# A change to a kernel

A Trainium2 kernel in raw Bass for eight cores. Each change is traced through the code before it is run; then its result is given, and at the end why.

## The inputs

From the reference program:

~~~python
kernel_name = 'mk_seq_postln_d1_jaxref_1024_9dcb24'
def setup_inputs(seed: int = 0):
    np.random.seed(seed)
    _w = jnp.asarray
    def _L0_attn_setup():
        import jax, jax.numpy as jnp
        import numpy as np
        B, S, D = (4, 2048, 1024)
        key = jax.random.key(seed)
        k1, k2 = jax.random.split(key)
        x = jax.random.normal(k1, (B, S, D), dtype=jnp.float32)
        W = jax.random.normal(k2, (2 * D, D), dtype=jnp.float32) * 0.02
        return {'x': x, 'W': W}
    _L0_attn_in = _L0_attn_setup()
    def _L0_ffn_setup():
        import jax, jax.numpy as jnp
        import numpy as np
        DIM = 1024
        def _reference_tuple_inner(x, W_r, W_k, W_v, mu_r, mu_k):
            B, T, C = x.shape
            x_prev = jnp.concatenate([jnp.zeros((B, 1, C), x.dtype), x[:, :-1, :]], axis=1)
            xr = mu_r * x + (1.0 - mu_r) * x_prev
            xk = mu_k * x + (1.0 - mu_k) * x_prev
            r = jax.nn.sigmoid(jnp.einsum('btc,dc->btd', xr, W_r))
            k = jnp.einsum('btc,dc->btd', xk, W_k)
            k_act = jnp.square(jax.nn.relu(k))
            out = r * jnp.einsum('btc,dc->btd', k_act, W_v)
            new_state = x[:, -1, :]
            return (out, new_state)
        key = jax.random.key(seed)
        ks = jax.random.split(key, 6)
        B, T, C = (8, 2048, DIM)
        x = jax.random.normal(ks[0], (B, T, C), dtype=jnp.float32)
        s = 1.0 / np.sqrt(C)
        W_r = jax.random.uniform(ks[1], (C, C), jnp.float32, -s, s)
        W_k = jax.random.uniform(ks[2], (C, C), jnp.float32, -s, s)
        W_v = jax.random.uniform(ks[3], (C, C), jnp.float32, -s, s)
        mu_r = jax.random.uniform(ks[4], (C,), jnp.float32)
        mu_k = jax.random.uniform(ks[5], (C,), jnp.float32)
        return {'x': x, 'W_r': W_r, 'W_k': W_k, 'W_v': W_v, 'mu_r': mu_r, 'mu_k': mu_k}
    _L0_ffn_in = _L0_ffn_setup()
    _d = {
        "L0_attn_x": _L0_attn_in["x"],
        "L0_attn_W": _L0_attn_in["W"],
        "L0_ffn_W_r": _L0_ffn_in["W_r"],
        "L0_ffn_W_k": _L0_ffn_in["W_k"],
        "L0_ffn_W_v": _L0_ffn_in["W_v"],
        "L0_ffn_mu_r": _L0_ffn_in["mu_r"],
        "L0_ffn_mu_k": _L0_ffn_in["mu_k"],
    }
    _x0 = _d["L0_attn_x"]
    _d["L0_attn_x"] = jax.random.normal(jax.random.fold_in(jax.random.key(seed), 1), (8, 2048, 1024), dtype=_x0.dtype)
    del _x0
    return _d
~~~

## The kernel

This version passes the check below. Parts that the changes do not touch are left out, as marked.

~~~python
import contextlib
import itertools
import numpy as np
import concourse.bass as bass
import concourse.mybir as mybir
from concourse.bass_utils import run_bass_kernel_spmd
F32 = mybir.dt.float32
BF16 = mybir.dt.bfloat16
AF = mybir.ActivationFunctionType
ALU = mybir.AluOpType
AX = mybir.AxisListType
S, D = 2048, 1024
NCH = D // 128
# ... lines 14 to 16 left out
KB = 1024
NST = 5
NROW = 6
STG_B = 513 * 4 + 12
ORDER = [15, 14, 13, 12, 11, 10, 9, 8, 7, 3, 6, 2, 5, 1, 4, 0]
POS = {q: p for p, q in enumerate(ORDER)}
def build_program():
    nc = bass.Bass("TRN2", target_bir_lowering=False)
    def din(name, shape):
        return nc.dram_tensor(name, shape, F32, kind="ExternalInput").ap()
# ... lines 27 to 34 left out
    x1t_d = nc.dram_tensor("x1t", [D, S + 128], F32, kind="Internal").ap()
    wc_d = nc.dram_tensor("wc", [3, 2, 7, 512, 512], BF16, kind="Internal").ap()
    ka_d = nc.dram_tensor("ka", [D, S], F32, kind="Internal").ap()
    r_d = nc.dram_tensor("r", [S, D], F32, kind="Internal").ap()
    def at(name, shape, dt, off):
        return nc.alloc_sbuf_tensor_at(name, shape, dt, offset=BASE + off, align_bytes=4).ap()
    def hilo(name, n, w, off):
        hi = at(name + "H", [128, n * w], BF16, off).rearrange("p (c w) -> p c w", w=w)
        lo = at(name + "L", [128, n * w], BF16, off + 2 * n * w).rearrange("p (c w) -> p c w", w=w)
        return hi, lo
    oA, oB, oC, oD, oE, oF, oG = 0, 32 * KB, 64 * KB, 96 * KB, 128 * KB, 160 * KB, 176 * KB
    oST = 192 * KB
    oX = oST + NST * STG_B
    oM = oX + 4 * KB
# ... lines 49 to 55 left out
    STG = [at(f"STG{i}", [128, 513], F32, oST + i * STG_B) for i in range(NST)]
    PROB = at("PROB", [128, 2048], F32, oD)
    PT = [at(f"PT{i}", [128, 1024], BF16, oD + 8 * KB + i * 2 * KB) for i in range(2)]
    Z = [at(f"Z{i}", [128, 1024], F32, oD + 12 * KB + i * 4 * KB) for i in range(2)]
# ... lines 60 to 65 left out
    def unit_out(u):
        return UO[oC + u % 2 * 14 * KB if u < 5 else oG if u < 7 else oF if u == 7 else oE]
# ... lines 68 to 70 left out
    WA = slots("WA", [oE, oE + 8 * KB, oG + 8 * KB, oF + 8 * KB, oF, oC, oG])
    WB = slots("WB", [oA, oA + 8 * KB, oB + 16 * KB, oA + 24 * KB, oA + 16 * KB, oB, oB + 8 * KB])
    W = [WA, WB, WA]
    AC = [[(seven(f"AC{b}{p}H", 256, o), seven(f"AC{b}{p}L", 256, o + 3584)) for p, o in enumerate(offs)]
          for b, offs in enumerate([[oC + 8 * KB, oC + 15 * KB, oC + 22 * KB, oD + 24 * KB],
                                    [oE + 16 * KB, oE + 23 * KB, oD + 10 * KB, oD + 17 * KB]])]
# ... lines 77 to 83 stand in the diff
    MASK = at("MASK", [128, 128], F32, oM + 512)
    MUR = at("MUR", [128, NCH], F32, oM + 1024)
    MUK = at("MUK", [128, NCH], F32, oM + 1056)
    NEGM = at("NEGM", [128, 1], F32, oM + 1088)
    MX4 = at("MX4", [128, 4], F32, oM + 1104)
# ... lines 89 to 91 left out
    BN = at("BN", [128, 12], F32, oM + 1152)
# ... lines 93 to 95 left out
    NEGH = at("NEGH", [128, 1], F32, oM + 1232)
    CONST0 = nc.alloc_sbuf_tensor_at("CONST0", [128, 1], F32, offset=BASE + oM + 1236, align_bytes=4)
    nc.const_aps.register(F32, 0.0, CONST0.ap())
    NM = [at(f"NM{i}", [128, 1], F32, oM + 1240 + 4 * i) for i in range(2)]
# ... lines 100 to 105 stand in the diff
    def sem(name):
        return stack.enter_context(nc.semaphore(name))
    ld_c = sem("ld_c")
    ld_st = [sem(f"ld_st{i}") for i in range(NST)]
    ld_z, st_x1, st_xt = ([sem(f"{n}{i}") for i in range(2)] for n in ("ld_z", "st_x1", "st_xt"))
# ... lines 111 to 117 stand in the diff
    v_step, v_st, v_p, v_pt = sem("v_step"), sem("v_st"), sem("v_p"), sem("v_pt")
    v_negm, v_z, v_var, v_x1 = sem("v_negm"), sem("v_z"), sem("v_var"), sem("v_x1")
    v_ut, v_w, v_mx, v_ac = sem("v_ut"), sem("v_w"), sem("v_mx"), sem("v_ac")
    v_c = {k: sem(f"v_c{k}") for k in (11, 22, 21, 12)}
# ... lines 122 to 131 stand in the diff
    def ws(d, h, cc, w):
        c = slice(h * 512, (h + 1) * 512)
        return "st", d[cc * 128:(cc + 1) * 128, c], w[0][:, cc, c], w[1][:, cc, c]
    CH = []
    N = {}
    def add(name, items):
        N[name] = (len(CH), len(CH) + len(items))
# ... lines 139 to 160 left out
    add("xq1b", [xs(1, cc, XQ[1]) for cc in range(4, 8)])
    unit(10)
    unit(11)
# ... lines 164 to 169 stand in the diff
    def half(name, a, b):
        return N[name][0] + a, N[name][0] + b
    CASTS = {15: half("xq2", 0, 4), 14: half("xq2", 4, 8), 12: N["xq1a"], 11: N["xq1b"],
# ... lines 173 to 175 left out
    MIXES = {ORDER[8 + x]: x for x in range(4)}
# ... lines 177 to 204 left out
    def tokens(n):
        return (3 - n % 8 // 2) * 512
    PROD = {1: (2, 0), 2: (0, 1), 3: (6, 2), 4: (1, 6), 5: (3, 3), 6: (4, 4), 7: (5, 5)}
# ... lines 208 to 215 stand in the diff
        elif k in (6, 7, 5):
            wait(v_u[{6: 2, 7: 3, 5: 4}[k]], n + 1)
        else:
            wait(v_c[{2: 11, 4: 21, 3: 12}[k]], n + 1)
    def summed(g):
        return 8 * (g // 4) + (3, 4, 7, 8)[g % 4]
    def tp(x):
        return TP[0] if x < 4 else TP[1 + x % 2]
    def su(x):
        return SU[0] if x < 4 else SU[x % 2]
    def pair_free(wait, x):
        if x >= 6:
            wait(v_ac, 2 * (x - 1))
        elif x >= 4:
            wait(pe_pv, first(4) + 2)
        elif x > 0:
            wait(v_ac, 2 * x)
    def sync_program(sy):
        def store_unit(u):
            sy.wait_ge(v_w, u + 1)
            o, p = unit_out(u), u % 4
            for h in range(2):
# ... lines 238 to 257 stand in the diff
                    load(n)
                return
            pair_free(sy.wait_ge, x)
            b, p = x // 4 - 8, x % 4
            t0 = (3 - b) * 512
            for e, c in enumerate((p + 4, p)):
                sy.dma_start(out=tp(x)[:, e * 512:(e + 1) * 512],
                             in_=ka_d[c * 128:(c + 1) * 128, t0:t0 + 512]).then_inc(ld_t[x % 2], 16)
        def store_out(o):
            b, (i, j, u) = o // 8, QUARTERS[o % 8]
            t0 = tokens(2 * b) + i * 256
            if b < 4:
# ... lines 270 to 280 stand in the diff
        def load_rows(g):
            if g >= NROW:
# ... lines 283 to 290 stand in the diff
        def store_rows(g):
            t = row0(g)
            if g < 15:
                sy.wait_ge(a_y, g + 1)
                sy.dma_start(out=y_d[t:t + 128, :], in_=X1[g % NROW]).then_inc(st_y[g % NROW], 16)
                return
            for h in range(2):
                c = slice(h * 512, (h + 1) * 512)
                sy.wait_ge(v_y, h + 1)
                sy.dma_start(out=y_d[t:t + 128, c], in_=X1[g % NROW][:, c]).then_inc(st_y[g % NROW], 16)
        for n in range(12):
            load(n)
        sy.dma_start(out=IDN, in_=ident_d).then_inc(ld_c, 16)
        sy.dma_start(out=MASK, in_=mask_d).then_inc(ld_c, 16)
        sy.dma_start(out=MUR, in_=mur_d).then_inc(ld_c, 16)
        sy.dma_start(out=MUK, in_=muk_d).then_inc(ld_c, 16)
# ... lines 307 to 317 left out
        sy.wait_ge(pe_pv, first(8) + 3)
        load_slot(0, 5, ld_w[0])
        load_unit(2)
        load_unit(3)
        for i in range(2):
            sy.wait_ge(st_xt[i], 16 * (POS[7] + 1))
        load_unit(4)
# ... lines 325 to 380 stand in the diff
            sy.wait_ge(st_y[i], 16 * ((16 - i + NROW - 1) // NROW + (1 if i == 15 % NROW else 0)))
    def gpsimd_program(gp):
        done = [0]
        def step(ins):
            ins.then_inc(g_step, 1)
            done[0] += 1
            gp.wait_ge(g_step, done[0])
        def load_z(q):
            gp.dma_start(out=Z[POS[q] % 2], in_=xtok_d[q * 128:(q + 1) * 128, :]).then_inc(ld_z[POS[q] % 2], 16)
        def rstd(m):
            if 16 <= m < 31:
                gp.wait_ge(a_sq, m - 15)
                if m >= 18:
                    gp.wait_ge(a_y, m - 17)
                step(gp.tensor_scalar(VE[m % 2], SQ[m % 2], 1.0 / D, EPS, op0=ALU.mult, op1=ALU.add))
            else:
                gp.wait_ge(v_var, m + 1 if m < 16 else 17)
            gp.tensor_tensor(RS[m % 2], VE[m % 2], NEGH, op=ALU.pow).then_inc(g_rs, 1)
# ... lines 399 to 411 stand in the diff
            else:
                gp.wait_ge(ld_t[x % 2], 32 * ((x - 32) // 2 + 1))
            if x < 5:
                if x > 0:
                    gp.wait_ge(v_ac, 2 * x)
                else:
                    gp.wait_ge(v_w, 12)
            elif x == 5:
                gp.wait_ge(pe_t, t_p(0, 0) + 1)
            else:
                gp.wait_ge(v_ac, 2 * (x - 1))
            a12, a22, a11, a21 = (tp(x)[:, k * 256:(k + 1) * 256] for k in range(4))
            s1, s2, s3, s4 = (su(x)[:, k * 256:(k + 1) * 256] for k in range(4))
            step(gp.tensor_tensor(s1, a21, a22, op=ALU.add))
            gp.tensor_tensor(s3, a11, a21, op=ALU.subtract)
            step(gp.tensor_tensor(s2, s1, a11, op=ALU.subtract))
            gp.tensor_tensor(s4, a12, s2, op=ALU.subtract).then_inc(g_s, 1)
        adds = [0]
        def residual(b, k):
            i, j, u = QUARTERS[k]
            g = 4 * (b - 8) + 2 * u + 1 - i
            c = slice(j * 512, (j + 1) * 512)
            gp.wait_ge(ld_x1[g % NROW], 16 * (g // NROW + 1))
            adds[0] += 1
            gp.wait_ge(v_rm, adds[0])
            gp.tensor_tensor(X1[g % NROW][:, c], X1[g % NROW][:, c], RR[g % NROW][:, c], op=ALU.add).then_inc(g_add, 1)
# ... lines 438 to 440 left out
        for i in range(2):
            dst = x1t_d[i * 512:(i + 1) * 512, 0:128].rearrange("(c p) s -> p c s", p=128)
            gp.dma_start(out=dst, in_=ZERO.rearrange("p (c s) -> p c s", s=128)).then_inc(st_zero, 16)
        gp.wait_ge(v_init, 1)
        gp.wait_ge(pe_p, 64)
        load_z(15)
        load_z(14)
        for m, q in enumerate(ORDER):
            x = MIXES[after(q)] if after(q) in MIXES else None
# ... lines 450 to 461 stand in the diff
                gp.wait_ge(a_xt, 2 * m + i + 1)
                dst = x1t_d[i * 512:(i + 1) * 512, (q + 1) * 128:(q + 2) * 128].rearrange("(c p) s -> p c s", p=128)
                gp.dma_start(out=dst, in_=XTS[i].rearrange("p (c s) -> p c s", s=128)).then_inc(st_xt[i], 16)
            if m < 14:
                gp.wait_ge(st_x1[m % 2], 16 * (m // 2 + 1))
# ... lines 467 to 510 stand in the diff
        def triple(out, a, b, at_first, at_last):
            te.matmul(out, a[0], b[0], start=at_first, stop=False)
            te.matmul(out, a[0], b[1], start=False, stop=False)
            return te.matmul(out, a[1], b[0], start=False, stop=at_last)
        def staged(n):
            te.wait_ge(v_st, plain(n))
        for cc in range(NCH):
# ... lines 518 to 596 left out
        def product(n, k):
            s, u, b = stage(n), n % 2, n // 2
            m, w = PROD[k]
            turn = 7 * n + ORDER_P.index(k)
            ps = bank(n, k)
            if k == 1 and n in (0, 8, 16):
                te.wait_ge(ld_w[s], 32 * (5 if s == 0 else 7))
            elif k == 6 and u == 0:
                te.wait_ge(v_ac, 8 * b + 8)
            elif k == 4 and n == 0:
                te.wait_ge(ld_wg, 32 * 2)
            if turn < 4:
# ... lines 609 to 616 stand in the diff
                    if k in (1, 2) and u == 0 and t == 0:
                        te.wait_ge(v_ac, 8 * b + 2 * p + 1)
                    if s == 0:
# ... lines 620 to 676 left out
    def vector_program(ve):
        done = [0]
        def step(ins):
            ins.then_inc(v_step, 1)
            done[0] += 1
            ve.wait_ge(v_step, done[0])
        def minus(out, high, full):
            return ve.scalar_tensor_tensor(out, high, -1.0, full, op0=ALU.mult, op1=ALU.add)
        def low_st(a, b):
# ... lines 686 to 692 stand in the diff
                ve.wait_ge(a_p, 4 * ss + j + 1)
                ps = PS[(ss % 2) * 4 + j]
                if kind == "K":
                    minus(K[tt][1][:, 4 * h + j, :], K[tt][0][:, 4 * h + j, :], ps).then_inc(v_p, 1)
                else:
                    c = slice(h * 512, (h + 1) * 512)
                    minus(V[tt][1][:, j, c], V[tt][0][:, j, c], ps).then_inc(v_p, 1)
        def flat(t, a, b):
# ... lines 701 to 712 stand in the diff
                ve.wait_ge(st_zero, 32)
            step(ve.tensor_tensor(UT[:, 0:512], b12, b11, op=ALU.subtract))
            ve.tensor_tensor(UT[:, 512:1024], b22, UT[:, 0:512], op=ALU.subtract).then_inc(v_ut, 1)
            for m, f in enumerate((b11, b21, b22)):
                ve.wait_ge(a_w, 5 * u + m + 1)
                minus(ol[:, m, :], oh[:, m, :], f)
            ve.wait_ge(v_ut, 2 * u + 1)
            ve.wait_ge(a_w, 5 * u + 4)
            step(minus(flat(ol, 3, 5), flat(oh, 3, 5), UT))
        def weight_2(u):
            b11, b12, b21, b22, oh, ol = unit_parts(u)
# ... lines 724 to 779 left out
        def variance(m, src, eps):
            for h in range(2):
                st = ve.bn_stats(BN[:, 6 * h:6 * h + 6], src[:, h * 512:(h + 1) * 512])
# ... lines 783 to 785 left out
        def normal(m, buf):
            ve.wait_ge(g_rs, m + 1)
            return ve.tensor_scalar(buf, buf, MV[m % 2][:, 0:1], RS[m % 2],
                                    op0=ALU.subtract, op1=ALU.mult)
        def attn_rows(q):
            m = POS[q]
            ve.wait_ge(ld_z[m % 2], 16 * (m // 2 + 1))
            ve.wait_ge(pe_pv, first(q) + G(q))
            z = Z[m % 2]
            ve.scalar_tensor_tensor(z[:, 0:512], PS[6], RZ[m % 2], z[:, 0:512],
                                    op0=ALU.mult, op1=ALU.add)
            ve.scalar_tensor_tensor(z[:, 512:1024], PS[7], RZ[m % 2], z[:, 512:1024],
                                    op0=ALU.mult, op1=ALU.add).then_inc(v_z, 1)
        def attn_stats(q):
# ... lines 800 to 811 stand in the diff
            ve.wait_ge(a_ac, 2 * x + 1)
            minus(flat(lo, 0, 3), flat(hi, 0, 3), tp(x)[:, 0:768]).then_inc(v_ac, 1)
# ... lines 814 to 819 stand in the diff
        for q in ORDER:
            prev, nxt = before(q), after(q)
            if prev is not None:
                attn_rows(prev)
# ... lines 824 to 850 left out
        def add_up(out, a, ps, count):
            ve.tensor_tensor(out, a, ps, op=ALU.add).then_inc(count, 1)
        def u2(n):
            ve.wait_ge(pe_m[6], n + 1)
            ve.wait_ge(a_u1, n + 1)
            if n > 0:
                ve.wait_ge(v_c[12], n)
            add_up(SN[1], SN[0], bank(n, 6), v_u[2])
        def u3(n):
            ve.wait_ge(pe_m[7], n + 1)
            ve.wait_ge(v_u[2], n + 1)
            if n > 0:
                ve.wait_ge(v_c[21], n)
            add_up(SN[2], SN[1], bank(n, 7), v_u[3])
        def u4(n):
            ve.wait_ge(v_u[3], n + 1)
            add_up(SN[1], SN[1], bank(n, 5), v_u[4])
        def quarter(b, k):
            i, j, u = QUARTERS[k]
            n, s, o = 2 * b + u, b // 4, 8 * b + k
# ... lines 871 to 974 stand in the diff
        quarter(11, 7)
        ve.wait_ge(ld_x1[15 % NROW], 16 * (15 // NROW + 1))
        ve.wait_ge(v_rm, 32)
        step(ve.tensor_tensor(x1[:, 512:1024], x1[:, 512:1024], rr[:, 512:1024], op=ALU.add))
        step(ve.bn_stats(BN[:, 6:12], x1[:, 512:1024]))
        step(ve.bn_aggr(MV[1], BN))
        ve.wait_ge(g_rs, 30)
        ve.tensor_scalar_add(VE[1], MV[1][:, 1:2], EPS).then_inc(v_var, 1)
        ve.wait_ge(g_rs, 32)
        for h in range(2):
            part = x1[:, h * 512:(h + 1) * 512]
            ve.tensor_scalar(part, part, MV[1][:, 0:1], RS[1], op0=ALU.subtract, op1=ALU.mult).then_inc(v_y, 1)
# ... lines 987 to 994 stand in the diff
                sc.wait_ge(pe_p, 4 * ss + j + 1)
                ps = PS[(ss % 2) * 4 + j]
                if kind == "K":
                    sc.copy(K[tt][0][:, 4 * h + j, :], ps).then_inc(a_p, 1)
                else:
                    sc.copy(V[tt][0][:, j, h * 512:(h + 1) * 512], ps).then_inc(a_p, 1)
        def flat(t, a, b):
            return t[:, a:b, :].rearrange("p m w -> p (m w)")
        def weight_unit(u):
            n = N[f"u{u}"][0]
            oh = unit_out(u)[0]
            if u == 8:
                sc.wait_ge(pe_s, first(12) + 4)
            elif u > 8 or u == 6:
                sc.wait_ge(st_w, 32 * u)
# ... lines 1010 to 1017 stand in the diff
        sc.wait_ge(v_init, 1)
        sc.copy(SM[0], NEGH)
# ... lines 1020 to 1060 left out
        def high_p_t(q, g):
            k, w = first(q) + g, wid(q, g)
            sc.wait_ge(pe_t, t_p(q, g) + 1)
            if k >= 2:
                sc.wait_ge(pe_pv, k - 1)
            sc.copy(PT[k % 2][:, 0:w], PS[4 + t_p(q, g) % 2][:, 0:w]).then_inc(a_pt, 1)
        def rows_t(q):
            for i in range(2):
                sc.wait_ge(pe_t, t_x(q, i) + 1)
# ... lines 1070 to 1075 stand in the diff
                sc.wait_ge(pe_pv, first(8) + 3)
            elif x == 4:
                sc.wait_ge(pe_s, 40)
            elif x == 6:
                sc.wait_ge(pe_pv, 40)
                for i in range(2):
                    sc.wait_ge(st_x1[i], 16 * 8)
                    sc.wait_ge(st_xt[i], 16 * 16)
            elif b >= 2 and p == 0:
                sc.wait_ge(pe_m[3], 2 * b - 2)
            if x < 32:
                sc.wait_ge(v_mx, 2 * x + 2)
            else:
                sc.wait_ge(ld_t[x % 2], 32 * ((x - 32) // 2 + 1))
            sc.copy(flat(AC[b % 2][p][0], 0, 3), tp(x)[:, 0:768]).then_inc(a_ac, 1)
        def high_sums(x):
            sc.wait_ge(g_s, x + 1)
            sc.copy(flat(AC[x // 4 % 2][x % 4][0], 3, 7), su(x)).then_inc(a_ac, 1)
# ... lines 1094 to 1099 stand in the diff
            prev, nxt = before(q), after(q)
            high_p_t(q, 0)
            if G(q) > 1:
# ... lines 1103 to 1105 left out
            if q == 8:
                sc.wait_ge(pe_s, first(8) + 3)
# ... lines 1108 to 1120 left out
            if prev is not None and q > 0:
                rows_t(prev)
            if q == 12:
                sc.wait_ge(pe_s, first(12) + 4)
# ... lines 1125 to 1131 stand in the diff
                sc.wait_ge(v_u[2], n)
            sc.copy(SN[0], bank(n, 1)).then_inc(a_u1, 1)
        def finish(b, k):
# ... lines 1135 to 1141 stand in the diff
                sc.activation(out=t, in_=t, func=AF.Square).then_inc(a_ka, 1)
            elif b < 8:
                sc.activation(out=t, in_=t, func=AF.Sigmoid).then_inc(a_sig, 1)
        def stats(m):
            g = m - 16
            x1 = X1[g % NROW]
            sc.wait_ge(g_add, summed(g))
            if g >= 2:
                sc.wait_ge(g_nb, g - 1)
            sc.activation(out=x1, in_=x1, func=AF.Identity, accum_out=SM[m % 2]).then_inc(a_sm, 1)
            sc.wait_ge(a_sm, g + 1)
            sc.activation(out=NM[m % 2], in_=SM[m % 2], func=AF.Identity, scale=-1.0 / D).then_inc(a_nm, 1)
            sc.wait_ge(a_nm, g + 1)
            sc.activation(out=RR[g % NROW], in_=x1, func=AF.Square, bias=NM[m % 2],
                          accum_out=SQ[m % 2]).then_inc(a_sq, 1)
        def rows(m):
            x1 = X1[(m - 16) % NROW]
# ... lines 1159 to 1198 stand in the diff
        blk.sync(sync_program)
        blk.gpsimd(gpsimd_program)
        blk.tensor(tensor_program)
# ... lines 1202 to 1223 left out
~~~

## The check

Each version is built for the chip and then run in the instruction-level simulator with its race detector on. The run must end, and the outputs must be finite and agree with the reference within bounds. A version can fail by a data race, a semaphore race, a deadlock, NaN or inf, wrong values, a read of memory that it has not written, or a refusal by the build. The simulator fills memory that was never written with NaN and refuses most reads of bytes that still belong to an earlier tile. The race detector takes semaphore waits and drains, with what follows from them, as order. Queue order serves between TensorE's matmuls and transposes, except in the row-tile case below; on another engine it does not order a compute instruction's write after an earlier compute instruction's read, whatever the distance. It also counts as data races, when nothing orders them, two engines on one PSUM bank and 32-partition quadrant, reads included; two matmuls from different row tiles of one tiling mode into one bank and quadrant; and two Pool instructions in which different Q7 cores both read or both write the same 16 partitions, the cores being counted from each operand's start partition. A wait on an engine's compute instruction covers its earlier compute instructions. Most reads of SBUF or PSUM bytes last written under another tensor's name are refused, padding included.

## Change 1, to the kernel above

~~~diff
--- before.py
+++ after.py
@@ -77,7 +77,7 @@
     TP = [at(f"TP{i}", [128, 1024], F32, o) for i, o in enumerate([oD + 4 * KB, oB + 24 * KB, oB + 28 * KB])]
     SU = [at(f"SU{i}", [128, 1024], F32, o) for i, o in enumerate([oX, oD])]
     SN = [at(f"SN{i}", [128, 512], F32, o) for i, o in enumerate([oE + 30 * KB, oC + 29 * KB, oD + 4 * KB])]
-    OUT = [at(f"OUT{i}", [128, 512], F32, o) for i, o in enumerate([oD + 6 * KB, oD + 8 * KB])]
+    OUT = [at(f"OUT{i}", [128, 512], F32, o) for i, o in enumerate([oD + 6 * KB, oD + 8 * KB, oST + 4 * STG_B])]
     RR = [at(f"RR{i}", [128, 1024], F32, oA + o * KB) for i, o in enumerate([0, 4, 24, 28, 8, 12])]
     X1 = [at(f"X1_{i}", [128, 1024], F32, o * KB) for i, o in enumerate([16, 20, 32, 36, 40, 44])]
     IDN = at("IDN", [128, 128], F32, oM)
@@ -100,6 +100,8 @@
     NB = [at(f"NB{i}", [128, 1], F32, oM + 1248 + 4 * i) for i in range(2)]
     SM = [at(f"SM{i}", [128, 1], F32, oM + 1256 + 4 * i) for i in range(2)]
     SQ = [at(f"SQ{i}", [128, 1], F32, oM + 1264 + 4 * i) for i in range(2)]
+    MUR1 = at("MUR1", [128, NCH], F32, oM + 1272)
+    MUK1 = at("MUK1", [128, NCH], F32, oM + 1304)
     ZERO = at("ZERO", [128, 512], F32, oX)
     PS = [nc.alloc_psum_tensor(f"ps{i}", [128, 512], F32).ap() for i in range(8)]
     stack = contextlib.ExitStack()
@@ -111,7 +113,8 @@
     st_zero, st_w = sem("st_zero"), sem("st_w")
     ld_w = [sem(f"ld_w{i}") for i in range(3)]
     ld_wg = sem("ld_wg")
-    ld_t, st_o = ([sem(f"{n}{i}") for i in range(2)] for n in ("ld_t", "st_o"))
+    ld_t = [sem(f"ld_t{i}") for i in range(2)]
+    st_o = [sem(f"st_o{i}") for i in range(3)]
     ld_r, ld_x1, st_y = ([sem(f"{n}{i}") for i in range(NROW)] for n in ("ld_r", "ld_x1", "st_y"))
     pe_p, pe_s, pe_t, pe_pv = sem("pe_p"), sem("pe_s"), sem("pe_t"), sem("pe_pv")
     pe_m = {m: sem(f"pe_m{m}") for m in range(1, 8)}
@@ -122,10 +125,10 @@
     v_u = {k: sem(f"v_u{k}") for k in (2, 3, 4)}
     v_rm, v_y, v_init = sem("v_rm"), sem("v_y"), sem("v_init")
     a_st, a_p, a_pt, a_exp, a_xt = sem("a_st"), sem("a_p"), sem("a_pt"), sem("a_exp"), sem("a_xt")
-    a_w, a_ac, a_u1, a_y = sem("a_w"), sem("a_ac"), sem("a_u1"), sem("a_y")
+    a_w, a_mx, a_ac, a_u1, a_y = sem("a_w"), sem("a_mx"), sem("a_ac"), sem("a_u1"), sem("a_y")
     a_re, a_ka, a_sig = sem("a_re"), sem("a_ka"), sem("a_sig")
     a_sm, a_nm, a_sq = sem("a_sm"), sem("a_nm"), sem("a_sq")
-    g_rs, g_nb, g_d, g_s, g_add = sem("g_rs"), sem("g_nb"), sem("g_d"), sem("g_s"), sem("g_add")
+    g_rs, g_nb, g_s, g_add = sem("g_rs"), sem("g_nb"), sem("g_s"), sem("g_add")
     g_step, g_zero = sem("g_step"), sem("g_zero")
     def xs(tt, cc, x):
         return "st", x0_d[cc * 128:(cc + 1) * 128, tt * 512:(tt + 1) * 512], x[0][:, cc, :], x[1][:, cc, :]
@@ -164,6 +167,15 @@
     add("xq0", [xs(0, cc, XQ[0]) for cc in range(NCH)])
     for x in range(32):
         mixed(x)
+    PLACE, NTH, OLD, last = [], [], [], {}
+    for n in range(len(CH)):
+        i = n % NST if n < N["m0"][0] else (n - N["m0"][0]) % 4
+        PLACE.append(i)
+        OLD.append(last.get(i))
+        NTH.append(1 if OLD[n] is None else NTH[OLD[n]] + 1)
+        last[i] = n
+    def landed(wait, n):
+        wait(ld_st[PLACE[n]], 16 * NTH[n])
     n_plain = list(itertools.accumulate(1 if c[0] == "st" else 0 for c in CH))
     def plain(n):
         return n_plain[n]
@@ -208,8 +220,13 @@
     ORDER_P = (1, 2, 6, 7, 5, 4, 3)
     QUARTERS = [(i, j, u) for u in range(2) for i, j in ((0, 0), (1, 1), (1, 0), (0, 1))]
     BANKS = (0, 1, 2, 3, 6, 7)
+    BANKS8 = (4, 5, 2, 3, 6, 7, 0, 1)
     def bank(n, k):
-        return PS[BANKS[(7 * n + ORDER_P.index(k)) % 6]]
+        t = 7 * n + ORDER_P.index(k)
+        return PS[BANKS[t % 6] if t < 14 else BANKS8[(t - 14) % 8]]
+    def kept(wait, n):
+        for i in range(3):
+            wait(st_o[i], 16 * ((n - i + 2) // 3))
     def product_read(wait, n, k):
         if k == 1:
             wait(a_u1, n + 1)
@@ -238,20 +255,22 @@
                 dst = wc_d[u // 4, h, :, p * 128:(p + 1) * 128, :].rearrange("m p w -> p m w")
                 sy.dma_start(out=dst, in_=o[h]).then_inc(st_w, 16)
         def load(n):
-            if n >= NST:
-                old = CH[n - NST]
+            if OLD[n] is not None:
+                old = CH[OLD[n]]
                 if old[0] == "st":
-                    sy.wait_ge(v_st, plain(n - NST))
+                    sy.wait_ge(v_st, plain(OLD[n]))
                 elif old[0] == "m":
                     sy.wait_ge(v_mx, old[2] + 1)
-                elif n - NST == N[f"u{old[2]}"][0]:
+                elif OLD[n] == N[f"u{old[2]}"][0]:
                     store_unit(old[2])
-            dst = STG[n % NST] if CH[n][0] == "m" else STG[n % NST][:, 0:512]
-            sy.dma_start(out=dst, in_=CH[n][1]).then_inc(ld_st[n % NST], 16)
+            dst = STG[PLACE[n]] if CH[n][0] == "m" else STG[PLACE[n]][:, 0:512]
+            sy.dma_start(out=dst, in_=CH[n][1]).then_inc(ld_st[PLACE[n]], 16)
+        def load_half(s, m, h, done):
+            src = wc_d[s, h, m, :, :].rearrange("(c p) w -> p c w", p=128)
+            sy.dma_start(out=W[s][m][:, h], in_=src).then_inc(done, 16)
         def load_slot(s, m, done):
-            src = wc_d[s, :, m, :, :].rearrange("h (c p) w -> p h c w", p=128)
             for h in range(2):
-                sy.dma_start(out=W[s][m][:, h], in_=src[:, h]).then_inc(done, 16)
+                load_half(s, m, h, done)
         def load_unit(x):
             if x < 32:
                 for n in range(*N[f"m{x}"]):
@@ -270,11 +289,11 @@
                 sy.wait_ge(a_ka, o + 1)
                 r0 = j * 512 + u * 256
                 dst = ka_d[r0:r0 + 256, t0:t0 + 256].rearrange("(t p) s -> p t s", p=128)
-                sy.dma_start(out=dst, in_=OUT[o % 2].rearrange("p (t s) -> p t s", s=256)).then_inc(st_o[o % 2], 16)
+                sy.dma_start(out=dst, in_=OUT[o % 3].rearrange("p (t s) -> p t s", s=256)).then_inc(st_o[o % 3], 16)
             else:
                 sy.wait_ge(a_sig, o - 32 + 1)
                 dst = r_d[t0 + u * 128:t0 + u * 128 + 128, j * 512:(j + 1) * 512]
-                sy.dma_start(out=dst, in_=OUT[o % 2]).then_inc(st_o[o % 2], 16)
+                sy.dma_start(out=dst, in_=OUT[o % 3]).then_inc(st_o[o % 3], 16)
         def row0(g):
             n, i = 16 + g // 2, 1 - g % 2
             return tokens(n) + i * 256 + n % 2 * 128
@@ -283,8 +302,7 @@
                 sy.wait_ge(st_y[g % NROW], 16 * (g // NROW))
             else:
                 sy.wait_ge(pe_m[(6, 7, 4)[g // 2]], 16)
-            for i in range(2):
-                sy.wait_ge(st_o[i], 16 * (16 + 4 * (g // 4 + 1)))
+            kept(sy.wait_ge, 40 + g // 4 * 8)
             t = row0(g)
             sy.dma_start(out=RR[g % NROW], in_=r_d[t:t + 128, :]).then_inc(ld_r[g % NROW], 16)
             sy.dma_start(out=X1[g % NROW], in_=x1_d[t:t + 128, :]).then_inc(ld_x1[g % NROW], 16)
@@ -325,56 +343,51 @@
         sy.wait_ge(pe_s, first(4) + 2)
         for m in (6, 2):
             load_slot(0, m, ld_wg)
-        load_unit(5)
+        for x in (5, 6, 7):
+            load_unit(x)
         for b in range(12):
             s = b // 4
-            x = 4 * b + 4
-            def ahead(j):
-                if x + j + 2 < 48:
-                    if x + j + 2 == 8:
-                        for i in range(2):
-                            sy.wait_ge(st_xt[i], 16 * 16)
-                    if x + j + 2 == 32:
-                        for i in range(2):
-                            sy.wait_ge(st_o[i], 16 * 16)
-                    load_unit(x + j + 2)
-            if s < 2:
-                ahead(0)
-                store_out(8 * b)
-                ahead(1)
-                store_out(8 * b + 1)
-                store_out(8 * b + 2)
-                ahead(2)
-                store_out(8 * b + 3)
-                ahead(3)
-                for j in range(4, 8):
-                    store_out(8 * b + j)
-                    if b == 7 and j < 7:
-                        load_rows(2 * j - 8)
-                        load_rows(2 * j - 7)
-                if b == 0:
-                    sy.wait_ge(pe_pv, 40)
-                    sy.wait_ge(pe_s, 40)
-                if b == 4:
-                    sy.wait_ge(pe_m[3], 8)
-                for m in ((0, 1, 4), (5, 3), (6, 2), ())[b % 4]:
-                    load_slot(s + 1, m, ld_w[s + 1])
-            else:
-                ahead(0)
-                if b > 8:
-                    store_rows(4 * (b - 8) - 2)
-                    store_rows(4 * (b - 8) - 1)
-                ahead(1)
-                ahead(2)
-                if 8 < b < 11:
-                    load_rows(4 * (b - 8) + 4)
-                    load_rows(4 * (b - 8) + 5)
-                ahead(3)
-                store_rows(4 * (b - 8))
-                store_rows(4 * (b - 8) + 1)
-                if b < 11:
-                    load_rows(4 * (b - 8) + 6)
-                    load_rows(4 * (b - 8) + 7)
+            for u in range(2):
+                y, t = 4 * b + 4 + 2 * u, 2 * (b - 8) + u
+                def refill(y):
+                    x = y + 4 if y + 4 < 32 else y + 2
+                    if 32 <= x < 48 or y + 4 < 32:
+                        if x == 8:
+                            for i in range(2):
+                                sy.wait_ge(st_xt[i], 16 * 16)
+                        if x == 32:
+                            kept(sy.wait_ge, 32)
+                        load_unit(x)
+                def store(k):
+                    store_out(8 * b + k)
+                    if k in (0, 2, 3, 5, 6) and b % 4 < 3:
+                        i = 5 * (b % 4) + (0, 2, 3, 5, 6).index(k)
+                        if i == 0 and b == 0:
+                            sy.wait_ge(pe_pv, 40)
+                            sy.wait_ge(pe_s, 40)
+                        elif i == 0:
+                            sy.wait_ge(pe_m[3], 8)
+                        if i < 14:
+                            load_half(s + 1, (0, 1, 4, 5, 3, 6, 2)[i // 2], i % 2, ld_w[s + 1])
+                    if b == 7 and 4 <= k < 7:
+                        load_rows(2 * k - 8)
+                        load_rows(2 * k - 7)
+                if s < 2:
+                    store(4 * u)
+                    refill(y)
+                    store(4 * u + 1)
+                    store(4 * u + 2)
+                    refill(y + 1)
+                    store(4 * u + 3)
+                else:
+                    refill(y)
+                    if t > 0:
+                        store_rows(2 * t - 2)
+                        store_rows(2 * t - 1)
+                    refill(y + 1)
+                    if t > 0 and 2 * t + 4 < 16:
+                        load_rows(2 * t + 4)
+                        load_rows(2 * t + 5)
         store_rows(14)
         store_rows(15)
         for i in range(NROW):
@@ -399,13 +412,6 @@
             if 16 <= m < 31:
                 gp.wait_ge(g_rs, m + 1)
                 gp.tensor_tensor(NB[m % 2], NM[m % 2], RS[m % 2], op=ALU.mult).then_inc(g_nb, 1)
-        def change(x):
-            pair_free(gp.wait_ge, x)
-            for e, n in enumerate(range(*N[f"m{x}"])):
-                st = STG[n % NST]
-                gp.wait_ge(ld_st[n % NST], 16 * (n // NST + 1))
-                gp.tensor_tensor(tp(x)[:, e * 512:(e + 1) * 512], st[:, 1:513], st[:, 0:512],
-                                 op=ALU.subtract).then_inc(g_d, 1)
         def sums(x):
             if x < 32:
                 gp.wait_ge(v_mx, 2 * x + 2)
@@ -450,12 +456,7 @@
             rstd(m)
             gp.wait_ge(v_x1, m + 1)
             gp.dma_start(out=x1_d[q * 128:(q + 1) * 128, :], in_=Z[m % 2]).then_inc(st_x1[m % 2], 16)
-            if x is not None:
-                change(x)
-            elif q == 4:
-                change(4)
-                change(5)
-            elif q == 0:
+            if q == 4:
                 sums(4)
                 sums(5)
             for i in range(2):
@@ -467,44 +468,22 @@
                 load_z(ORDER[m + 2])
             if x is not None:
                 sums(x)
-        for b in range(12):
-            x = 4 * b + 4
-            def ahead(f, j):
-                if x + j < (32 if f is change else 48):
-                    f(x + j)
-            if b < 8:
-                if b > 0:
-                    ahead(sums, 0)
-                    ahead(change, 1)
-                    ahead(sums, 1)
-                ahead(change, 2)
-                ahead(change, 3)
-                ahead(sums, 2)
-                ahead(sums, 3)
-                ahead(change, 4)
-                if b == 7:
-                    sums(36)
-            else:
-                m = 16 + 4 * (b - 8)
-                residual(b, 0)
-                ahead(sums, 1)
-                if b > 8:
-                    rstd(m - 2)
-                residual(b, 1)
-                if b > 8:
-                    rstd(m - 1)
-                residual(b, 2)
-                ahead(sums, 2)
-                residual(b, 3)
-                ahead(sums, 3)
-                residual(b, 4)
-                rstd(m)
-                residual(b, 5)
-                rstd(m + 1)
-                ahead(sums, 4)
-                residual(b, 6)
-                if b < 11:
-                    residual(b, 7)
+        for x in range(6, 37):
+            sums(x)
+        for t in range(8):
+            b, k, y = 8 + t // 2, 4 * (t % 2), 36 + 2 * t
+            if y + 1 < 48:
+                sums(y + 1)
+            residual(b, k)
+            if t > 0:
+                rstd(2 * t + 14)
+                rstd(2 * t + 15)
+            residual(b, k + 1)
+            if y + 2 < 48:
+                sums(y + 2)
+            residual(b, k + 2)
+            if t < 7:
+                residual(b, k + 3)
         rstd(30)
         rstd(31)
     def tensor_program(te):
@@ -609,8 +588,11 @@
                 te.wait_ge(a_exp, 40)
             elif turn < 6:
                 te.wait_ge(v_z, 16)
+            elif turn in (14, 15):
+                te.wait_ge(a_xt, 32)
             else:
-                product_read(te.wait_ge, (turn - 6) // 7, ORDER_P[(turn - 6) % 7])
+                old = turn - (6 if turn < 14 else 8)
+                product_read(te.wait_ge, old // 7, ORDER_P[old % 7])
             ac = AC[b % 2]
             for t in range(2 if s == 0 else 1):
                 for p in range(4):
@@ -686,7 +668,7 @@
             for n in range(a, b):
                 _, _, hi, lo = CH[n]
                 ve.wait_ge(a_st, plain(n))
-                minus(lo, hi, STG[n % NST][:, 0:512]).then_inc(v_st, 1)
+                minus(lo, hi, STG[PLACE[n]][:, 0:512]).then_inc(v_st, 1)
         def low_p(ss):
             kind, h, tt = proj(ss)
             for j in range(4):
@@ -701,12 +683,12 @@
             return t[:, a:b, :].rearrange("p m w -> p (m w)")
         def unit_parts(u):
             n = N[f"u{u}"][0]
-            return tuple(STG[(n + k) % NST][:, 0:512] for k in range(4)) + unit_out(u)
+            return tuple(STG[PLACE[n + k]][:, 0:512] for k in range(4)) + unit_out(u)
         def weight_1(u):
             n = N[f"u{u}"][0]
             b11, b12, b21, b22, oh, ol = unit_parts(u)
             for k in range(4):
-                ve.wait_ge(ld_st[(n + k) % NST], 16 * ((n + k) // NST + 1))
+                landed(ve.wait_ge, n + k)
             if u > 0:
                 ve.wait_ge(v_w, u)
             else:
@@ -800,12 +782,12 @@
             ve.wait_ge(v_z, POS[q] + 1)
             variance(POS[q], Z[POS[q] % 2], EPS / 4)
         def mix(x):
-            mu = MUK if x < 16 else MUR
+            mu1 = MUK1 if x < 16 else MUR1
             for e, n in enumerate(range(*N[f"m{x}"])):
                 cc = x % 4 + 4 * (1 - e)
                 t = tp(x)[:, e * 512:(e + 1) * 512]
-                ve.wait_ge(g_d, 2 * x + e + 1)
-                ve.scalar_tensor_tensor(t, t, mu[:, cc:cc + 1], STG[n % NST][:, 0:512],
+                ve.wait_ge(a_mx, 2 * x + e + 1)
+                ve.scalar_tensor_tensor(t, STG[PLACE[n]][:, 0:512], mu1[:, cc:cc + 1], t,
                                         op0=ALU.mult, op1=ALU.add).then_inc(v_mx, 1)
         def low_unit(x):
             hi, lo = AC[x // 4 % 2][x % 4]
@@ -814,6 +796,8 @@
             ve.wait_ge(a_ac, 2 * x + 2)
             minus(flat(lo, 3, 7), flat(hi, 3, 7), su(x)).then_inc(v_ac, 1)
         ve.wait_ge(ld_c, 64)
+        for mu, mu1 in ((MUR, MUR1), (MUK, MUK1)):
+            step(ve.tensor_scalar(mu1, mu, -1.0, 1.0, op0=ALU.mult, op1=ALU.add))
         for g in range(4):
             row_max(15, g)
         neg_max(15)
@@ -871,104 +855,48 @@
             c = 11 + 10 * i + j
             if o == 1:
                 ve.wait_ge(pe_pv, first(0))
-            elif 2 <= o < 64:
-                ve.wait_ge(st_o[o % 2], 16 * (o // 2))
-            elif o >= 66:
-                ve.wait_ge(v_rm, o - 65)
-            elif o >= 64:
-                ve.wait_ge(st_o[o % 2], 16 * 32)
+            elif 3 <= o < 67:
+                ve.wait_ge(st_o[o % 3], 16 * (o // 3))
+            elif o >= 67:
+                ve.wait_ge(v_rm, o - 66)
             ve.wait_ge(pe_m[{11: 2, 22: 5, 21: 4, 12: 3}[c]], n + 1)
             if c == 11:
                 ve.wait_ge(a_u1, n + 1)
             else:
                 ve.wait_ge(v_u[{22: 3, 21: 3, 12: 4}[c]], n + 1)
-            add_up(OUT[o % 2], SN[{11: 0, 22: 2, 21: 2, 12: 1}[c]], bank(n, {11: 2, 22: 5, 21: 4, 12: 3}[c]), v_c[c])
+            add_up(OUT[o % 3], SN[{11: 0, 22: 2, 21: 2, 12: 1}[c]], bank(n, {11: 2, 22: 5, 21: 4, 12: 3}[c]), v_c[c])
             if s == 2:
                 g = 4 * (b - 8) + 2 * u + 1 - i
                 rr = RR[g % NROW][:, j * 512:(j + 1) * 512]
                 ve.wait_ge(ld_r[g % NROW], 16 * (g // NROW + 1))
                 ve.wait_ge(v_c[c], n + 1)
-                ve.tensor_tensor(rr, rr, OUT[o % 2], op=ALU.mult).then_inc(v_rm, 1)
-        quarter(0, 0)
-        attn_rows(0)
+                ve.tensor_tensor(rr, rr, OUT[o % 3], op=ALU.mult).then_inc(v_rm, 1)
         mix(4)
-        attn_stats(0)
-        mix(5)
-        u2(0)
-        normal(15, Z[1]).then_inc(v_x1, 1)
-        u3(0)
-        quarter(0, 1)
-        u4(0)
-        low_unit(4)
-        quarter(0, 2)
-        low_unit(5)
-        mix(6)
-        quarter(0, 3)
-        mix(7)
-        quarter(0, 4)
-        u2(1)
-        low_unit(6)
-        u3(1)
-        quarter(0, 5)
-        u4(1)
-        low_unit(7)
-        quarter(0, 6)
-        quarter(0, 7)
-        for b in range(1, 8):
-            x, n = 4 * b + 4, 2 * b
-            more = x < 32
-            if more:
-                mix(x)
-            quarter(b, 0)
-            low_unit(x)
-            u2(n)
-            if more:
-                mix(x + 1)
-            u3(n)
-            quarter(b, 1)
-            u4(n)
-            low_unit(x + 1)
-            quarter(b, 2)
-            if more:
-                mix(x + 2)
-            quarter(b, 3)
-            if more:
-                mix(x + 3)
-            low_unit(x + 2)
-            quarter(b, 4)
-            u2(n + 1)
-            low_unit(x + 3)
-            u3(n + 1)
-            quarter(b, 5)
-            u4(n + 1)
-            quarter(b, 6)
-            quarter(b, 7)
-        for b in range(8, 12):
-            x, n = 4 * b + 4, 2 * b
-            more = x < 48
-            quarter(b, 0)
-            if more:
-                low_unit(x)
-            u2(n)
-            u3(n)
-            quarter(b, 1)
-            u4(n)
-            if more:
-                low_unit(x + 1)
-            quarter(b, 2)
-            quarter(b, 3)
-            if more:
-                low_unit(x + 2)
-            quarter(b, 4)
-            u2(n + 1)
-            if more:
-                low_unit(x + 3)
-            u3(n + 1)
-            quarter(b, 5)
-            u4(n + 1)
-            quarter(b, 6)
-            if b < 11:
-                quarter(b, 7)
+        for b in range(12):
+            for u in range(2):
+                n, k, y = 2 * b + u, 4 * u, 4 * b + 4 + 2 * u
+                quarter(b, k)
+                if n == 0:
+                    attn_rows(0)
+                    attn_stats(0)
+                    mix(5)
+                if y < 48:
+                    low_unit(y)
+                u2(n)
+                if y + 2 < 32:
+                    mix(y + 2)
+                u3(n)
+                if n == 0:
+                    normal(15, Z[1]).then_inc(v_x1, 1)
+                quarter(b, k + 1)
+                u4(n)
+                if y < 48:
+                    low_unit(y + 1)
+                quarter(b, k + 2)
+                if y + 3 < 32:
+                    mix(y + 3)
+                if n < 23:
+                    quarter(b, k + 3)
         x1, rr = X1[15 % NROW], RR[15 % NROW]
         ve.wait_ge(g_add, 29)
         ve.bn_stats(BN[:, 0:6], x1[:, 0:512])
@@ -987,8 +915,8 @@
     def scalar_program(sc):
         def high_st(a, b):
             for n in range(a, b):
-                sc.wait_ge(ld_st[n % NST], 16 * (n // NST + 1))
-                sc.copy(CH[n][2], STG[n % NST][:, 0:512]).then_inc(a_st, 1)
+                landed(sc.wait_ge, n)
+                sc.copy(CH[n][2], STG[PLACE[n]][:, 0:512]).then_inc(a_st, 1)
         def high_p(ss):
             kind, h, tt = proj(ss)
             for j in range(4):
@@ -1010,8 +938,8 @@
             elif 2 <= u < 5:
                 sc.wait_ge(st_w, 32 * (u - 1))
             for m, k in enumerate((0, 2, 3)):
-                sc.wait_ge(ld_st[(n + k) % NST], 16 * ((n + k) // NST + 1))
-                sc.copy(oh[:, m, :], STG[(n + k) % NST][:, 0:512]).then_inc(a_w, 1)
+                landed(sc.wait_ge, n + k)
+                sc.copy(oh[:, m, :], STG[PLACE[n + k]][:, 0:512]).then_inc(a_w, 1)
             for h in range(2):
                 sc.wait_ge(v_ut, 2 * u + h + 1)
                 sc.copy(flat(oh, 3 + 2 * h, 5 + 2 * h), UT).then_inc(a_w, 1)
@@ -1070,6 +998,14 @@
                 if q < 15:
                     sc.wait_ge(st_xt[i], 16 * POS[q])
                 sc.copy(XTS[i], PS[4 + t_x(q, i) % 2]).then_inc(a_xt, 1)
+        def scale(x):
+            mu = MUK if x < 16 else MUR
+            pair_free(sc.wait_ge, x)
+            for e, n in enumerate(range(*N[f"m{x}"])):
+                cc = x % 4 + 4 * (1 - e)
+                landed(sc.wait_ge, n)
+                sc.activation(out=tp(x)[:, e * 512:(e + 1) * 512], in_=STG[PLACE[n]][:, 1:513],
+                              func=AF.Identity, scale=mu[:, cc:cc + 1]).then_inc(a_mx, 1)
         def high_pieces(x):
             b, p = x // 4, x % 4
             if x == 0:
@@ -1094,6 +1030,7 @@
         def high_unit(x):
             high_pieces(x)
             high_sums(x)
+        sc.wait_ge(ld_c, 64)
         for g in range(4):
             expo(15, g)
         for q in ORDER:
@@ -1125,7 +1062,10 @@
             if q in CASTS and q != 8:
                 high_st(*CASTS[q])
             if q in MIXES:
+                scale(MIXES[q])
                 high_pieces(MIXES[q])
+        scale(4)
+        scale(5)
         def copy_u1(n):
             sc.wait_ge(pe_m[1], n + 1)
             if n > 0:
@@ -1135,7 +1075,7 @@
             i, j, u = QUARTERS[k]
             n, o = 2 * b + u, 8 * b + k
             sc.wait_ge(v_c[11 + 10 * i + j], n + 1)
-            t = OUT[o % 2]
+            t = OUT[o % 3]
             if b < 4:
                 sc.activation(out=t, in_=t, func=AF.Relu).then_inc(a_re, 1)
                 sc.wait_ge(a_re, o + 1)
@@ -1159,40 +1099,36 @@
             sc.wait_ge(g_nb, m - 15)
             sc.activation(out=x1, in_=x1, func=AF.Identity, bias=NB[m % 2], scale=RS[m % 2]).then_inc(a_y, 1)
         for b in range(12):
-            n, x = 2 * b, 4 * b + 4
-            more = x < 48
-            m = 16 + 4 * (b - 8)
-            copy_u1(n)
-            if more and b > 0:
-                high_unit(x)
-            finish(b, 0)
-            if b == 0:
-                rows_t(4)
-                rows_t(0)
-                high_unit(x)
-            if b > 8:
-                stats(m - 2)
-            if more:
-                high_unit(x + 1)
-            if b > 8:
-                stats(m - 1)
-                rows(m - 2)
-                rows(m - 1)
-            for k in range(1, 4):
-                finish(b, k)
-            copy_u1(n + 1)
-            if more:
-                high_unit(x + 2)
-            if b >= 8:
-                stats(m)
-            if more:
-                high_unit(x + 3)
-            if b >= 8:
-                stats(m + 1)
-                rows(m)
-                rows(m + 1)
-            for k in range(4, 8):
-                finish(b, k)
+            for u in range(2):
+                n, k, y, m = 2 * b + u, 4 * u, 4 * b + 4 + 2 * u, 4 * b + 2 * u - 18
+                copy_u1(n)
+                if y < 48:
+                    high_unit(y)
+                if b < 8:
+                    finish(b, k)
+                    if n == 0:
+                        rows_t(4)
+                    if y + 2 < 32:
+                        scale(y + 2)
+                    high_unit(y + 1)
+                    finish(b, k + 1)
+                    if y + 3 < 32:
+                        scale(y + 3)
+                    if n == 0:
+                        rows_t(0)
+                    finish(b, k + 2)
+                    finish(b, k + 3)
+                    continue
+                if n > 16:
+                    stats(m)
+                if y < 48:
+                    high_unit(y + 1)
+                if n > 16:
+                    stats(m + 1)
+                    rows(m)
+                    rows(m + 1)
+                for i in range(4):
+                    finish(b, k + i)
         stats(30)
         rows(30)
     with nc.Block() as blk:
~~~

### Trace

1. The diff, in order.
 - OUT gains a third buffer at `oST + 4 * STG_B`, the bytes of STG[4].
 - MUR1 and MUK1 are added at oM+1272 and oM+1304. `st_o` becomes three semaphores, `a_mx` is added and `g_d` dropped.
 - PLACE/OLD/NTH replace `n % NST`. Chunks from m0 on use four slots.
 - `bank` uses eight banks from turn 14. `kept` is added.
 - Sync: `load`, `load_half`, store_out, load_rows and the main loop.
 - Pool: `change` is removed, sums(4) and sums(5) move to q==4, and the tail loop is new.
 - TensorE: waits of turns 14, 15 and later.
 - Vector: `mix`, MUR1/MUK1, the `quarter` waits and the main loop.
 - Scalar: `scale`, a wait on ld_c, and the main loop.

2. Arithmetic. The old value was (cur−prev)·mu+prev. The new one is mu·cur from `STG[PLACE[n]][:, 1:513]` plus (1−mu)·prev through `mu1`. These are equal. MUR1 is `mu*-1+1`, written by a Vector `step` after `ld_c` 64. Scalar now waits `ld_c` 64 before it reads MUR. The scale is a [128,1] fp32 operand, which the Trainium skill's ScalarE page allows. SQ ends at oM+1272, where MUR1 starts, and MUK1 ends at 1336. Growth is 64 bytes; BASE is not printed, so no total can be formed.

3. Staging slots. Below m0, OLD is n−5. From m0 on, two-chunk units alternate between slots 0,1 and 2,3. A load waits `v_mx` for unit x−2 (`old[2] + 1`). Does that cover Scalar's read of columns 1:513? Mix waits `a_mx` 2x+e+1 first, so it does. NTH counts loads per slot, and each load follows consumption of the previous one, so two DMAs never share a semaphore in flight.

4. OUT[2] on STG[4]. The last STG[4] chunk belongs to plain chunks; its readers are the Scalar copy and the Vector `minus`, which raises v_st. Is Vector's write at o=2 ordered after its own earlier read? TensorE consumes those chunks behind `staged` (`v_st`), and quarter(0,2) waits `pe_m[4]`. This closes. No load from m0 on goes to slot 4. The OUT[2] bytes read by the sync store are written under that name first.

5. Counts of `st_o`. o=3 waits st_o[0]≥16. o=64 waits st_o[1]≥336, where stores 1,4,…,61 are 21. o=66 waits st_o[0]≥352, stores 0..63 being 22. o=67 waits `v_rm` 1, the multiply of o=64. kept(32) gives 11,11,10, and kept(40) gives 14,13,13. All match.

6. Banks. Turns 8..13 sit in 2,3,6,7,0,1. Turns 14,15 take 4,5, and 16..21 take 2,3,6,7,0,1, each waiting for turn−8's reader. Turn 22 takes 4 and waits for turn 14's reader. Banks 4 and 5 last held transposes that Scalar copies out; `a_xt` 32 is rows_t(0)'s second copy. k=5's bank has two Vector readers, and v_u[4] follows both. No bank collision.

7. TP and SU. scale(6) waits v_ac 10, i.e. low_unit(4), whose second half follows g_s and so sums(4). scale(0) writes TP[0], inside PROB. Row block 8 has 1152 columns, reaching 512 bytes into TP[0]. Scalar has by then waited for block 8's transposes and, through `rows_t(prev)`, for its finished rows. Block 7 uses only the first 4 KiB. sums(5) writes SU[1] over PROB behind `pe_t` of t_p(0,0).

8. The seam at n=0. Scalar: scale(4), scale(5), copy_u1(0), high_unit(4), finish(0,0), rows_t(4), scale(6), high_unit(5), finish(0,1), scale(7), rows_t(0). Vector: mix(4), quarter(0,0), attn_rows(0), attn_stats(0), mix(5), low_unit(4), u2, mix(6), u3, normal(15), quarter(0,1), u4, low_unit(5), quarter(0,2), mix(7). Pool: sums(4) (v_mx 10, v_ac 8), sums(5) (v_mx 12), a_xt 30, rstd(15), v_x1 16. Is there a cycle? high_unit(4) needs only mix(4) and sums(4). rstd(15) needs sums(5) and rows_t(4), neither needing normal(15). scale(7) needs v_ac 12, low_unit(5), after quarter(0,1), which needs normal(15) and so g_rs 16. No cycle among the printed engines.

9. TensorE at the seam. normal(15) moved behind u3(0), which waits pe_m[7]≥1. The place of block 0's row transposes is in left-out lines. If they stood ahead of product (0,7), this would lock; nothing printed shows that. Likewise mix(x) for x<4 sits in left-out Vector lines, while scale(x) now comes at the end of Scalar's iteration. high_pieces(x) already stood there, waiting on the same v_mx. The risk stays open.

10. Sync before and within the loop. load_unit(6) needs mix(4) and load_unit(7) needs mix(5). Those need nothing that sync has yet to issue, since slots 6 and 2 were issued before load_unit(5). Refill(4) loads unit 8 behind st_xt 256 and v_mx of unit 6; refill(5) needs mix(7). refill(28) and refill(29) load nothing, refill(30) loads x=32 behind kept(32), and refill(45) loads 47. Units 8..47 are each loaded once.

11. Weight halves. i=5·(b%4)+0..4 gives 0..14, with 14 skipped, so 14 halves raise ld_w to 224 = 32·7. First trips wait pe_pv 40 and pe_s 40, and later pe_m[3] 8. Each slot gets both halves.

12. A middle trip, n=2. high_unit(8) overwrites AC[0] behind pe_m[3]≥2. TensorE needs v_ac 9..16, from units 4..7, all done by n=1. sums(8) needs v_mx 18, issued in n=1. high_pieces(6) at n=1 waits st_x1 128 and st_xt 256; st_x1 128 follows normal(15) and st_xt 256 follows rows_t(0), both of n=0.

13. Row tail. RR[2] lies on weight slot 3, used by product 5, while the named wait is pe_m[7]. Is that a race? load_rows(2) follows store_out(61), whose quarter (7,5) waited pe_m[5]≥16, so it closes. At t=1 sync stores rows 0,1 and loads 6,7 behind st_y[0], st_y[1]. Rows 14,15 load at t=5. Scalar stats(16) needs g_add 3, present after t=0. rows(16) needs rstd(16), behind residual(8,4), which needs quarter (8,4) and a_u1 18, issued first by Scalar.

14. Last trip. At t=7 Pool makes three residuals, 31 in all. Vector waits 29, and stats(30) waits summed(14)=31. quarter(11,7) follows the loop and releases finish(11,7). rstd(31) rewrites RS[1]; a_sq 15, waited in rstd(30), comes after rows(29) on Scalar. This closes.

15. Weighing. No fault appears in the printed lines. The riskiest new access is OUT[2] over STG[4], closed by v_st through TensorE to `pe_m`; the riskiest order is normal(15) behind u3(0) together with the in-loop mixes, resting partly on unseen lines. A pass is forecast, with deadlock the chief alternative.

Verdict before the run: it passes the check (chance of passing: 71 in 100).

### Result

The version passed the check. It also gave the right result on a Trainium2 chip.

## Why change 1 passed

A near version deadlocked:

~~~text
DeadlockException: Deadlock detected!
simulate(): machine quiescent with 5 timeline(s) still parked — deadlock:
  Core 0: ACT waits for PL, PL waits for ACT.
  Core 0: ACT is stuck at I-11587 (EventSemaphore, just before kernel.py:1029): g_s (Sem192) is 4 and must be >= 5. PL I-1146 (TensorTensor, kernel.py:434) would add 1, but comes 15 instructions after I-1131, where PL is stuck; 43 more instructions would add to it.
  Core 0: PL is stuck at I-1131 (EventSemaphore, just before kernel.py:465): a_xt (Sem178) is 28 and must be >= 29. ACT I-11595 (TensorCopy, kernel.py:1000) would add 1, but comes 8 instructions after I-11587, where ACT is stuck; 3 more instructions would add to it.
[cut]
~~~

From that version to this one:

~~~diff
--- before.py
+++ after.py
@@ -457,5 +457,5 @@
             gp.wait_ge(v_x1, m + 1)
             gp.dma_start(out=x1_d[q * 128:(q + 1) * 128, :], in_=Z[m % 2]).then_inc(st_x1[m % 2], 16)
-            if q == 0:
+            if q == 4:
                 sums(4)
                 sums(5)
~~~

The most fragile place is the seam at n=0. The change moves Scalar's `rows_t(4)` and `rows_t(0)` behind `high_unit(4)`, whose `high_sums(4)` waits `g_s` 5. Only Pool's `sums(4)` raises `g_s` from 4 to 5.

In the row loop Pool reaches q=4 at m=14 and then waits `a_xt` 29 and 30, which `rows_t(4)` raises. `sums(4)` must therefore stand before that wait, and `if q == 4:` puts it there. Its inputs do not need `rows_t(4)`: `v_mx` 10 comes from `mix(4)`. `sums(5)` needs `mix(5)`, behind `attn_rows(0)`; the load of row block 0 was issued at m=13.

The near version has `if q == 0:`, which is m=15. Its message shows the resulting cycle: ACT stuck with `g_s` 4 of 5, Pool stuck at `a_xt` 28 of 29, each one's missing increment behind the other's wait. The kernel before the change also had these sums at q=0, but there Scalar ran both `rows_t` calls before `high_unit(4)`.

The rule, from code and message: each engine's stream is in order, so a wait cannot pass if its increment stands behind a wait that needs the first.

The trace in hindsight. No step was found whose conclusion is false. One statement in step 8 is too narrow: `high_unit(4)` does not need "only mix(4) and sums(4)", since `high_pieces(4)` also waits `pe_s` 40; the run shows no lock there. Step 8 decided it: it lists Scalar's `high_unit(4)` ahead of `rows_t(4)` and Pool's `sums(4)` ahead of `a_xt` 30, and finds no cycle. It did not check that the load for `attn_rows(0)` precedes `sums(5)`; the code issues it at m=13. Recounts agree, among them `st_o` 336 and 352, 14 weight halves making 224, and 31 residuals. Step 9 rested on left-out TensorE and Vector lines; the pass settles its doubt about a lock there, and the unformed space total of step 2. Step 4 leans on TensorE's left-out use of the staged chunks.

To carry over. When a change moves one engine's copies behind a wait on another engine's result, check that the other engine issues that result before its own wait for those copies, at the exact loop trip where the two meet.
